# A change to a kernel

A Trainium2 kernel in Tile. Each change is traced through the code before it is run; then its result is given, and at the end why.

## The inputs

From the reference program:

~~~python
kernel_name = 'mk_prb_d2_jaxref_r4_6b225a'
~~~

The reference program's inputs, by name, type and shape:

~~~text
L0_attn_x: float32 [2, 2048, 256]
L0_attn_c_attn_w: float32 [256, 768]
L0_attn_c_attn_b: float32 [768]
L0_attn_c_proj_w: float32 [256, 256]
L0_attn_c_proj_b: float32 [256]
L0_ffn_ln_g: float32 [256]
L0_ffn_ln_b: float32 [256]
L0_ffn_abel_w: float32 [256, 256]
L0_ffn_abel_b: float32 [256]
L0_ffn_gate_w_moe: float32 [256, 8]
L0_ffn_gate_b_moe: float32 [8]
L0_ffn_w1: float32 [8, 256, 1024]
L0_ffn_b1: float32 [8, 1024]
L0_ffn_w2: float32 [8, 1024, 256]
L0_ffn_b2: float32 [8, 256]
L0_ffn_gens: float32 [3, 256, 256]
L0_ffn_mix_w: float32 [512, 1]
L0_ffn_mix_b: float32 [1]
L1_attn_in_proj_w: float32 [1024, 256]
L1_attn_conv_w: float32 [512, 1, 4]
L1_attn_conv_b: float32 [512]
L1_attn_x_proj_w: float32 [48, 512]
L1_attn_dt_proj_w: float32 [512, 16]
L1_attn_dt_proj_b: float32 [512]
L1_attn_A_log: float32 [512, 16]
L1_attn_D: float32 [512]
L1_attn_out_proj_w: float32 [256, 512]
L1_ffn_weight: float32 [256, 256]
L1_ffn_alpha: float32 [1]
L1_ffn_bias: float32 [256]
~~~

## The kernel

This version passes the check below. Parts that the changes do not touch are left out, as marked.

~~~python
from contextlib import ExitStack
import numpy as np
import concourse.bass as bass
import concourse.tile as tile
from concourse import mybir
from concourse.masks import make_identity
from concourse._compat import with_exitstack
F32 = mybir.dt.float32
AF = mybir.ActivationFunctionType
ALU = mybir.AluOpType
AX = mybir.AxisListType
PSUM = bass.MemoryType.PSUM
DRAM = bass.MemoryType.DRAM
P = 128
B = 2
S = 2048
D = 256
NT = B * S // P
TPB = S // P
CH = 512
H = 16
HS = 16
NG = 4
E = 8
# ... lines 25 to 30 left out
DI = 512
NB = DI // P
DS = 16
DC = 4
DR = 16
# ... lines 36 to 39 left out
SQUARINGS = 18
# ... lines 41 to 43 left out
def _place(table, sizes):
    at = 0
# ... lines 46 to 80 left out
def tile_model(ctx: ExitStack, tc: tile.TileContext, t, out):
    nc = tc.nc
    const = ctx.enter_context(tc.tile_pool(name="const", bufs=1))
# ... lines 84 to 87 left out
    def col(name):
        a, z = _COLS[name]
        return cols[:, a:z]
    def row(name):
        a, z = _ROWS[name]
        return rows[:, a:z]
    ident = const.tile([P, P], F32, name="ident")
# ... lines 95 to 97 left out
    xa = const.tile([P, NT, D], F32, name="xa")
# ... lines 99 to 105 left out
    def stats_of(pool, src, n, name):
        st = pool.tile([P, n, 6], F32, tag="st", name=f"st_{name}")
        mv = pool.tile([P, n, 2], F32, tag="mv", name=f"mv_{name}")
# ... lines 109 to 120 left out
    out_tiles = out.rearrange("(n p) d -> p n d", p=P)
    QT = CH // P
    NCH = NT // QT
    with ExitStack() as c0:
# ... lines 125 to 131 left out
        with tc.tile_pool(name="x1", bufs=1) as x1p:
            xn1T = x1p.tile([P, 2, B * S], F32, name="xn1T")
            with tc.tile_pool(name="pa", bufs=2) as pa, tc.tile_pool(
                name="pa_w", bufs=1
            ) as pa_w, tc.tile_pool(name="pa_ps", bufs=4, space=PSUM) as pa_ps, tc.tile_pool(
                name="pa_pg", bufs=1, space=PSUM
            ) as pa_pg, tc.tile_pool(name="pa_pa", bufs=3, space=PSUM) as pa_pa:
                for c in range(NCH):
                    xg = xa[:, c * QT : (c + 1) * QT, :]
# ... lines 141 to 148 left out
                for c in range(NCH):
                    xg = xa[:, c * QT : (c + 1) * QT, :]
                    mv = stats_of(pa, xg, QT, f"a{c}")
# ... lines 152 to 158 left out
                    for k in range(2):
# ... lines 160 to 167 left out
                        nc.scalar.activation(
# ... lines 169 to 171 left out
                            scale=col("ln_g")[:, k : k + 1],
                            bias=col("ln_b")[:, k : k + 1],
# ... lines 174 to 205 left out
                    nc.gpsimd.tensor_tensor(
                        xg, xg, row("b_proj").unsqueeze(1).to_broadcast([P, QT, D]), ALU.add
# ... lines 208 to 213 left out
                nc.vector.tensor_tensor(
                    lg, logits, row("gate_b").unsqueeze(1).to_broadcast([P, NT, E]), ALU.add
                )
            routes = route(tc, row, ones, lg, n2_d, x_d, keep, stage)
            attention(tc, t, col, row, ident, ones, xn1T, xa, rot)
        experts(tc, t, col, row, ident, xa, rot, ab_d, x_d, y_d, routes)
    state_space(tc, t, col, row, ident, ones, xa, out_tiles, stats_of, rstd_of)
def exponentials(tc, t, row, ident, ones, pool, ps_pool, rot):
# ... lines 222 to 224 left out
    for k in range(2):
        nc.gpsimd.tensor_copy(eye[:, k, k * P : (k + 1) * P], ident)
    def product(lt, r, name):
        ps = ps_pool.tile([P, 2, D], F32, tag="misc", name=name)
        for m in range(2):
            for k in range(2):
                nc.tensor.matmul(
                    ps[:, m, :],
                    lhsT=lt[:, k, m * P : (m + 1) * P],
                    rhs=r[:, k, :],
                    start=(k == 0),
                    stop=(k == 1),
                )
        return ps
    def transposed(r, tag, bufs, name):
        ps = ps_pool.tile([P, 2, D], F32, tag="misc", name=f"{name}_ps")
        for m in range(2):
            for k in range(2):
                nc.tensor.transpose(
                    ps[:, k, m * P : (m + 1) * P], r[:, m, k * P : (k + 1) * P], ident
                )
        rt = pool.tile([P, 2, D], F32, tag=tag, bufs=bufs, name=name)
        nc.scalar.copy(rt, ps)
        return rt
    left = None
    for g in range(3):
        a = pool.tile([P, 2, D], F32, tag="ga", bufs=1, name=f"ga{g}")
        nc.sync.dma_start(a, t["gens"][g])
        at = pool.tile([P, 2, D], F32, tag="gat", bufs=1, name=f"gat{g}")
        nc.sync.dma_start(at, t["gens_t"][g])
        ab = pool.tile([P, 2, D], F32, tag="r", bufs=2, name=f"ab{g}")
        nc.scalar.activation(ab, a, AF.Abs)
        ps = ps_pool.tile([P, 2, D], F32, tag="misc", name=f"nrm{g}")
# ... lines 258 to 261 left out
        yield
        on = pool.tile([P, SQUARINGS], F32, tag="on", bufs=1, name=f"on{g}")
        nc.vector.tensor_scalar(on, row("thr"), norm, None, ALU.is_lt)
# ... lines 265 to 268 left out
        scale = down[:, SQUARINGS - 1 : SQUARINGS]
# ... lines 270 to 276 left out
        yield
        nc.vector.tensor_scalar(at, at, scale, None, ALU.mult)
        nc.vector.tensor_scalar(a, a, scale, 1.0 / TERMS, ALU.mult, ALU.mult)
        r = pool.tile([P, 2, D], F32, tag="r", bufs=2, name=f"r{g}")
        nc.vector.tensor_tensor(r, a, eye, ALU.add)
        yield
        for k in range(TERMS - 1, 0, -1):
            ps = product(at, r, f"h{g}_{k}")
            r = pool.tile([P, 2, D], F32, tag="r", bufs=2, name=f"r{g}_{k}")
            nc.vector.scalar_tensor_tensor(r, ps, 1.0 / k, eye, ALU.mult, ALU.add)
            yield
        rt = transposed(r, "rt", 1, f"rt{g}")
        yield
        for i in range(SQUARINGS):
            j = SQUARINGS - 1 - i
            ps = product(rt, r, f"q{g}_{i}")
            keep = pool.tile([P, 2, D], F32, tag="ga", bufs=1, name=f"keep{g}_{i}")
            nc.scalar.activation(keep, r, AF.Copy, scale=off[:, j : j + 1])
            r = pool.tile([P, 2, D], F32, tag="r", bufs=2, name=f"r{g}_q{i}")
            nc.vector.scalar_tensor_tensor(r, ps, on[:, j : j + 1], keep, ALU.mult, ALU.add)
            yield
            if i < SQUARINGS - 1:
                rt = transposed(r, "rt", 1, f"rt{g}_{i}")
                yield
        if g == 0:
            left = transposed(r, "left", 1, "left0")
        elif g == 1:
            ps = product(r, left, "left1_ps")
            left = pool.tile([P, 2, D], F32, tag="left", bufs=1, name="left1")
            nc.scalar.copy(left, ps)
        else:
            ps = product(left, r, "rot_ps")
            nc.scalar.copy(rot, ps)
        yield
def attention(tc, t, col, row, ident, ones, xn1T, xa, rot):
    nc = tc.nc
    NJ = S // CH
    QT = CH // P
    HC = CH // 2
    BF = mybir.dt.bfloat16
    with ExitStack() as ctx:
        w = ctx.enter_context(tc.tile_pool(name="at_w", bufs=1))
        qk = ctx.enter_context(tc.tile_pool(name="at_qk", bufs=3))
        vp = ctx.enter_context(tc.tile_pool(name="at_v", bufs=2))
        pp = ctx.enter_context(tc.tile_pool(name="at_p", bufs=3))
        sm = ctx.enter_context(tc.tile_pool(name="at_s", bufs=2))
        ex = ctx.enter_context(tc.tile_pool(name="at_e", bufs=1))
        ps_s = ctx.enter_context(tc.tile_pool(name="at_ps", bufs=3, space=PSUM))
        ps_v = ctx.enter_context(tc.tile_pool(name="at_pv", bufs=1, space=PSUM))
        ps_m = ctx.enter_context(tc.tile_pool(name="at_pm", bufs=1, space=PSUM))
        wq = w.tile([P, 2, NG, P], F32, name="wq")
        nc.sync.dma_start(wq, t["wq"])
        wk = w.tile([P, 2, NG, P], F32, name="wk")
        nc.sync.dma_start(wk, t["wk"])
# ... lines 331 to 340 left out
        nc.gpsimd.tensor_copy(identb, ident)
        masks = []
        for step, name in ((1, "mask_qk"), (-1, "mask_kq")):
# ... lines 344 to 354 left out
            masks.append(mask)
# ... lines 356 to 358 left out
        for i in range(2):
            pl = w.tile([P, QT, NG, 32], F32, name=f"place{i}")
            nc.gpsimd.memset(pl, 0.0)
            places.append(pl)
        def project(b, g):
            u = f"{b}_{g}"
            qT = qk.tile([P, S], F32, tag="qT", name=f"qT_{u}")
            kT = qk.tile([P, S], F32, tag="kT", name=f"kT_{u}")
            made = {"qT": qT, "kT": kT}
            def steps():
                for c in range(NJ // 2):
                    for dst, wt, bias in ((qT, wq, "bq"), (kT, wk, "bk")):
                        ps = ps_s.tile([P, 2, CH], F32, tag="sc", name=f"{bias}_{u}_{c}")
                        for h in range(2):
                            at = b * S + (2 * c + h) * CH
                            for k in range(2):
                                nc.tensor.matmul(
                                    ps[:, h, :],
                                    lhsT=wt[:, k, g, :],
                                    rhs=xn1T[:, k, at : at + CH],
                                    start=(k == 0),
                                    stop=(k == 1),
                                )
                        nc.scalar.activation(
                            dst[:, 2 * c * CH : (2 * c + 2) * CH],
                            ps.rearrange("p h c -> p (h c)"),
                            AF.Identity,
                            bias=col(bias)[:, g : g + 1],
                        )
                        yield
            return made, steps()
        def project_v(b, g, made):
            u = f"{b}_{g}"
            v = made["v"] = vp.tile([P, TPB, NG, 32], F32, tag="v", name=f"v_{u}")
# ... lines 393 to 395 left out
            for i in range(TPB):
                at = b * S + i * P
                for k in range(2):
                    nc.tensor.matmul(
                        ps[:, i],
                        lhsT=xn1T[:, k, at : at + P],
# ... lines 402 to 405 left out
            bv = row("bv")[:, g * GW : (g + 1) * GW].rearrange("p (j i) -> p j i", i=HS)
            for j in range(NG):
                nc.vector.tensor_tensor(
                    v[:, :, j, 0:HS],
                    ps[:, :, j * HS : (j + 1) * HS],
                    bv[:, j : j + 1, :].to_broadcast([P, TPB, HS]),
                    ALU.add,
                )
        def maxima(b, g, made):
            qT, kT = made["qT"], made["kT"]
            for j in range(NJ):
                u = f"{b}_{g}_{j}"
                best = sm.tile([P, QT, NG, NJ], F32, tag="best", name=f"best_{u}")
                for i in range(QT):
                    qs = slice(j * CH + i * P, j * CH + (i + 1) * P)
                    for c in range(j + 1):
                        n = CH if c < j else (i + 1) * P
                        for pr in range(2):
                            ps = ps_s.tile([P, 2, CH], F32, tag="sc", name=f"m_{u}_{i}_{c}_{pr}")
# ... lines 425 to 445 left out
                            if (i, c, pr) == (QT - 1, j, 1):
# ... lines 447 to 450 left out
                                pt = ps_m.tile([P, CH], F32, tag="misc", name=f"mt_{u}")
                                for q in range(QT):
                                    nc.tensor.transpose(
                                        pt[:, q * P : (q + 1) * P],
                                        pl[:, q].rearrange("p j i -> p (j i)"),
                                        ident,
                                    )
                                js = slice(j * CH, (j + 1) * CH)
                                nc.vector.tensor_tensor(qT[:, js], qT[:, js], pt, ALU.add)
                            yield
        def attend(b, g, made, attn):
            qT, kT, v = made["qT"], made["kT"], made["v"]
# ... lines 463 to 476 left out
            def finish(j, pv):
                u = f"{b}_{g}_{j}"
                raw = sm.tile([P, 2, HC], F32, tag="raw", bufs=1, name=f"raw_{u}")
                nc.scalar.copy(raw, pv)
                tr = ps_m.tile([P, 2, 2, 2, 2, 32], F32, tag="misc", name=f"tr_{u}")
                for pr in range(2):
                    for k in range(2):
                        nc.tensor.transpose(
                            tr[:, pr, k].rearrange("p h f i -> p (h f i)"),
                            raw[:, pr, k * P : (k + 1) * P],
                            ident,
# ... lines 488 to 490 left out
                for pr in range(2):
                    for f in range(2):
                        n0 = 2 * f
                        c0 = (g * NG + 2 * pr) * HS
                        nc.vector.tensor_tensor(
                            attn[j][:, n0 : n0 + 2, c0 : c0 + 2 * HS].rearrange("p k (h i) -> p k h i", i=HS),
                            tr[:, pr, :, :, f, 0:HS],
                            inv[:, pr, :, :, f].unsqueeze(3).to_broadcast([P, 2, 2, HS]),
# ... lines 499 to 501 left out
            for j in range(NJ):
                if g == 0:
                    attn[j] = vp.tile([P, QT, D], F32, tag="attn", bufs=4, name=f"attn_{b}_{j}")
                pv = ps_v.tile([P, 2, HC], F32, tag="pv", name=f"pv_{b}_{g}_{j}")
                nc.tensor.matmul(
                    pv.rearrange("p a (b c) -> p (a b) c", c=P),
                    lhsT=zeros,
                    rhs=zeros.unsqueeze(1).to_broadcast([P, QT, P]),
# ... lines 510 to 512 left out
                for kb in range(QT * (j + 1)):
                    off = max(0, kb - QT * j) * P
                    for pr in (1, 0):
                        ps = ps_s.tile([P, 2, CH], F32, tag="sc", name=f"s_{b}_{g}_{j}_{kb}_{pr}")
                        pt = pp.tile([P, 2, CH], F32, tag="pt", name=f"p_{b}_{g}_{j}_{kb}_{pr}")
# ... lines 518 to 535 left out
                        nc.scalar.activation(
                            pt[:, :, off:CH], ps[:, :, off:CH], AF.Exp, scale=float(HS) ** -0.5
# ... lines 538 to 541 left out
                        yield
# ... lines 543 to 545 left out
                if g == NG - 1:
                    done.append(output(b, j, attn[j]))
        def output(b, j, attn):
            aT = sm.tile([P, 2, CH], F32, tag="aT", bufs=1, name=f"aT_{b}_{j}")
            for k in range(2):
                ps = ps_m.tile([P, CH], F32, tag="misc", name=f"aTp_{b}_{j}_{k}")
                for i in range(QT):
                    nc.tensor.transpose(
                        ps[:, i * P : (i + 1) * P], attn[:, i, k * P : (k + 1) * P], ident
                    )
                nc.scalar.copy(aT[:, k, :], ps)
                yield
            for c in range(2):
                po = ps_m.tile([P, 2, D], F32, tag="misc", name=f"po_{b}_{j}_{c}")
                for i in range(2):
                    at = (2 * c + i) * P
                    for k in range(2):
                        nc.tensor.matmul(
                            po[:, i, :],
                            lhsT=aT[:, k, at : at + P],
# ... lines 566 to 569 left out
                n0 = b * TPB + j * QT + 2 * c
                nc.vector.tensor_tensor(xa[:, n0 : n0 + 2, :], xa[:, n0 : n0 + 2, :], po, ALU.add)
                yield
        groups = [(b, g) for b in range(B) for g in range(NG)]
        rotate = exponentials(tc, t, row, ident, ones, ex, ps_m, rot)
        n_units = 2 * QT * NJ * (NJ + 1) // 2
        rot_every = len(groups) * n_units // (3 * (5 + TERMS - 1 + 2 * SQUARINGS))
        made, attn, done = {}, {}, []
        made[0], steps = project(*groups[0])
        for _ in steps:
            pass
        tick = 0
        for s in range(len(groups) + 1):
            ahead, first, second = iter(()), iter(()), iter(())
            if s + 1 < len(groups):
                made[s + 1], ahead = project(*groups[s + 1])
            if s < len(groups):
                first = maxima(*groups[s], made[s])
            if s > 0:
                second = attend(*groups[s - 1], made[s - 1], attn)
            if s < len(groups):
                project_v(*groups[s], made[s])
            for i in range(n_units):
                next(first, None)
                next(second, None)
                if i % (n_units // 6) == n_units // 12:
                    next(ahead, None)
                tick += 1
                if tick % rot_every == 0:
                    next(rotate, None)
                elif done and tick % rot_every == 1 and next(done[0], done) is done:
                    done.pop(0)
            for x in (first, second, ahead):
                for _ in x:
                    pass
        for x in (*done, rotate):
            for _ in x:
                pass
def route(tc, row, ones, lg, n2_d, x_d, keep, stage):
    nc = tc.nc
    full = [P, NT, E]
    wts = keep.tile([P, TOP, NT], F32, name="wts")
    slots = keep.tile([P, TOP, NT], mybir.dt.int32, name="slots")
    wrow = keep.tile([P, MT], mybir.dt.int32, name="wrow")
    who = keep.tile([P, MT], F32, name="who")
    with tc.tile_pool(name="rt", bufs=1) as gp, tc.tile_pool(name="rt_ps", bufs=1, space=PSUM) as pp:
        iota = row("iota").unsqueeze(1).to_broadcast(full)
        late = gp.tile([P, E], F32, name="late")
        nc.vector.tensor_scalar(late, row("iota"), float(E), None, ALU.add)
        late = late.unsqueeze(1).to_broadcast(full)
        tmp = gp.tile(full, F32, name="tmp")
        best, picks = [], []
        for i in range(TOP):
            m = gp.tile([P, NT], F32, name=f"best{i}")
            nc.vector.tensor_reduce(m, lg, AX.X, ALU.max)
            nc.vector.tensor_tensor(tmp, lg, m.unsqueeze(2).to_broadcast(full), ALU.is_equal)
            nc.vector.tensor_scalar(tmp, tmp, -float(E), None, ALU.mult)
            nc.vector.tensor_tensor(tmp, tmp, late, ALU.add)
            at = gp.tile([P, NT], F32, name=f"at{i}")
            nc.vector.tensor_reduce(at, tmp, AX.X, ALU.min)
            pick = gp.tile(full, F32, name=f"pick{i}")
            nc.vector.tensor_tensor(pick, iota, at.unsqueeze(2).to_broadcast(full), ALU.is_equal)
            best.append(m)
            picks.append(pick)
# ... lines 634 to 636 left out
        both = gp.tile(full, F32, name="both")
# ... lines 638 to 649 left out
        rank = pp.tile(full, F32, name="rank")
# ... lines 651 to 657 left out
        tot = pp.tile(full, F32, name="tot")
# ... lines 659 to 673 left out
        for i in range(KT // E):
            nc.vector.tensor_scalar(
                steps[:, i * E : (i + 1) * E], row("iota"), float(SL), float(i * E * SL), ALU.mult, ALU.add
            )
        over = gp.tile([P, E, KT], F32, name="over")
        nc.vector.tensor_tensor(
            over,
            upto[:, :, NT - 1 : NT].to_broadcast([P, E, KT]),
            steps.unsqueeze(1).to_broadcast([P, E, KT]),
            ALU.is_gt,
        )
        tiles = gp.tile([P, E], F32, name="tiles")
# ... lines 686 to 689 left out
        nc.vector.tensor_tensor(base, ends, tiles, ALU.subtract)
        nc.vector.tensor_scalar(base, base, float(SL), None, ALU.mult)
        place = gp.tile(full, F32, name="place")
        nc.vector.tensor_tensor(place, upto.rearrange("p e n -> p n e"), tot, ALU.subtract)
        nc.vector.tensor_tensor(place, place, rank, ALU.add)
        nc.vector.tensor_tensor(place, place, base.unsqueeze(1).to_broadcast(full), ALU.add)
        for i in range(TOP):
            nc.vector.tensor_tensor(tmp, place, picks[i], ALU.mult)
            at = gp.tile([P, NT], F32, name=f"slot{i}")
            nc.vector.tensor_reduce(at, tmp, AX.X, ALU.add)
            nc.vector.tensor_copy(slots[:, i, :], at)
# ... lines 701 to 703 left out
        nc.vector.tensor_tensor(
            past,
            ends[:, 0 : E - 1].unsqueeze(1).to_broadcast([P, MT, E - 1]),
            num.unsqueeze(2).to_broadcast([P, MT, E - 1]),
# ... lines 708 to 716 left out
        nc.vector.tensor_tensor(w2nd, best[1], best[0], ALU.subtract)
        nc.scalar.activation(w2nd, w2nd, AF.Exp)
# ... lines 719 to 721 left out
        for i in range(TOP):
            nc.vector.tensor_tensor(
                picks[i], picks[i], wts[:, i, :].unsqueeze(2).to_broadcast(full), ALU.mult
# ... lines 725 to 727 left out
    for n0 in range(0, NT, W):
        rows = stage.tile([P, W, D], F32, tag="rows", name=f"rows_{n0}")
        nc.sync.dma_start(rows, n2_d[:, n0 : n0 + W, :])
        for w in range(W):
            for i in range(TOP):
                nc.gpsimd.indirect_dma_start(
                    out=x_d[:, :],
                    out_offset=bass.IndirectOffsetOnAxis(
                        ap=slots[:, i, n0 + w : n0 + w + 1], axis=0
# ... lines 737 to 741 left out
def experts(tc, t, col, row, ident, xa, rot, ab_d, x_d, y_d, routes):
    nc = tc.nc
    wd, wts, slots, wrow, who = routes
    with ExitStack() as ctx:
        mp = ctx.enter_context(tc.tile_pool(name="mo", bufs=1))
# ... lines 747 to 750 left out
        nc.vector.tensor_tensor(
            hot,
            who.unsqueeze(2).to_broadcast([P, MT, E]),
            row("iota").unsqueeze(1).to_broadcast([P, MT, E]),
            ALU.is_equal,
        )
        b1 = col("b1").rearrange("p (e f) -> p f e", f=NF)
        part = mp.tile([P, MT, E], F32, name="part")
        for f in range(NF):
            nc.vector.tensor_tensor(
                part, hot, b1[:, f : f + 1, :].to_broadcast([P, MT, E]), ALU.mult
            )
            nc.vector.tensor_reduce(b1s[:, :, f], part, AX.X, ALU.add)
        with ExitStack() as c1:
            wp = c1.enter_context(tc.tile_pool(name="mo_w", bufs=3))
            hp = c1.enter_context(tc.tile_pool(name="mo_h", bufs=2))
            ps_x = c1.enter_context(tc.tile_pool(name="mo_px", bufs=2, space=PSUM))
            ps_h = c1.enter_context(tc.tile_pool(name="mo_ph", bufs=4, space=PSUM))
            ps_o = c1.enter_context(tc.tile_pool(name="mo_po", bufs=2, space=PSUM))
            w1v = t["w1"].rearrange("e p k f -> (e p) (k f)")
            w2v = t["w2"].rearrange("e p f d -> (e p) (f d)")
            for i in range(MT):
# ... lines 773 to 781 left out
                xg = hp.tile([P, 2, D], F32, tag="xg", name=f"xg_{i}")
                nc.sync.dma_start(
                    xg, x_d[i * SL : (i + 1) * SL, :].rearrange("(h p) d -> p h d", p=P)
                )
                px = ps_x.tile([P, 2, SL], F32, tag="x", name=f"px_{i}")
                for k in range(2):
                    for h in range(2):
                        nc.tensor.transpose(
                            px[:, k, h * P : (h + 1) * P], xg[:, h, k * P : (k + 1) * P], ident
                        )
                xT = hp.tile([P, 2, SL], F32, tag="xT", name=f"xT_{i}")
                for k in range(2):
                    nc.vector.tensor_scalar(
                        xT[:, k, :],
                        px[:, k, :],
                        col("ln_g")[:, k : k + 1],
                        col("ln_b")[:, k : k + 1],
# ... lines 799 to 802 left out
                for f in range(NF):
                    ph = ps_h.tile([P, SL], F32, tag="h", name=f"h_{i}_{f}")
# ... lines 805 to 812 left out
                    nc.scalar.activation(hT[:, f, :], ph, AF.Gelu, bias=b1s[:, i, f : f + 1])
# ... lines 814 to 828 left out
        with ExitStack() as c2:
            gp = c2.enter_context(tc.tile_pool(name="mo_y", bufs=4))
            fp = c2.enter_context(tc.tile_pool(name="mo_f", bufs=2))
            ps_f = c2.enter_context(tc.tile_pool(name="mo_pf", bufs=5, space=PSUM))
            ps_t = c2.enter_context(tc.tile_pool(name="mo_pt", bufs=3, space=PSUM))
            pb = ps_t.tile([P, 2, E], F32, tag="t", name="b2T_ps")
            for k in range(2):
                nc.tensor.transpose(pb[:, k, :], b2[:, k * P : (k + 1) * P], ident[0:E, 0:E])
# ... lines 837 to 844 left out
            for n0 in range(0, NT, W):
                ys = []
                for i in range(TOP):
                    y = gp.tile([P, W, D], F32, tag="y", name=f"y_{n0}_{i}")
                    for w in range(W):
                        nc.gpsimd.indirect_dma_start(
# ... lines 851 to 853 left out
                            in_offset=bass.IndirectOffsetOnAxis(
                                ap=slots[:, i, n0 + w : n0 + w + 1], axis=0
                            ),
                        )
                    ys.append(y)
                mo = fp.tile([P, W, D], F32, tag="mo", name=f"mo_{n0}")
                for w in range(W):
                    nc.scalar.activation(
                        mo[:, w, :], ys[0][:, w, :], AF.Copy, scale=wts[:, 0, n0 + w : n0 + w + 1]
                    )
                    nc.vector.scalar_tensor_tensor(
                        mo[:, w, :],
                        ys[1][:, w, :],
                        wts[:, 1, n0 + w : n0 + w + 1],
# ... lines 868 to 871 left out
                moT = fp.tile([P, 2, W * P], F32, tag="moT", name=f"moT_{n0}")
                for k in range(2):
                    pt = ps_t.tile([P, W * P], F32, tag="t", name=f"moT_{n0}_{k}")
                    for w in range(W):
                        nc.tensor.transpose(
                            pt[:, w * P : (w + 1) * P], mo[:, w, k * P : (k + 1) * P], ident
                        )
                    nc.scalar.copy(moT[:, k, :], pt)
                pw = ps_t.tile([E, W * P], F32, tag="t", name=f"wT_{n0}")
                for w in range(W):
                    nc.tensor.transpose(pw[:, w * P : (w + 1) * P], wd[:, n0 + w, :], ident)
                wT = fp.tile([E, W * P], F32, tag="wT", name=f"wTs_{n0}")
                nc.vector.tensor_copy(wT, pw)
                both = fp.tile([P, W, 2, D], F32, tag="both", name=f"both_{n0}")
                nc.sync.dma_start(both[:, :, 0, :], ab_d[:, n0 : n0 + W, :])
                for c in range(W // 2):
                    pn = ps_f.tile([P, 2, D], F32, tag="f", name=f"pn_{n0}_{c}")
# ... lines 889 to 892 left out
                                pn[:, i, :],
                                lhsT=moT[:, k, w * P : (w + 1) * P],
                                rhs=rot[:, k, :],
                                start=(k == 0),
                                stop=False,
                            )
                        nc.tensor.matmul(
                            pn[:, i, :], lhsT=wT[:, w * P : (w + 1) * P], rhs=b2r, start=False, stop=True
                        )
                    nc.vector.tensor_copy(both[:, 2 * c : 2 * c + 2, 1, :], pn)
                mixed = fp.tile([P, W, 2 * D], F32, tag="mixed", name=f"mixed_{n0}")
                nc.vector.tensor_tensor(
                    mixed,
                    both.rearrange("p w s d -> p w (s d)"),
                    row("mix_w").unsqueeze(1).to_broadcast([P, W, 2 * D]),
                    ALU.mult,
                )
                g = fp.tile([P, W], F32, tag="g", name=f"g_{n0}")
                nc.vector.tensor_reduce(g, mixed, AX.X, ALU.add)
                nc.scalar.activation(g, g, AF.Sigmoid, bias=row("mix_b"))
                diff = fp.tile([P, W, D], F32, tag="diff", name=f"diff_{n0}")
                nc.gpsimd.tensor_tensor(diff, both[:, :, 1, :], both[:, :, 0, :], ALU.subtract)
                nc.vector.tensor_tensor(diff, diff, g.unsqueeze(2).to_broadcast([P, W, D]), ALU.mult)
                nc.gpsimd.tensor_tensor(diff, diff, both[:, :, 0, :], ALU.add)
                nc.vector.tensor_tensor(xa[:, n0 : n0 + W, :], xa[:, n0 : n0 + W, :], diff, ALU.add)
def state_space(tc, t, col, row, ident, ones, xa, out_tiles, stats_of, rstd_of):
    nc = tc.nc
# ... lines 920 to 934 stand in the diff
        nc.sync.dma_start(w_x, t["x_proj"])
        w_dt = w.tile([DR, DI], F32, name="w_dt")
        nc.sync.dma_start(w_dt, t["dt_proj"])
        w_out = w.tile([P, NB, D], F32, name="w_out")
        nc.sync.dma_start(w_out, t["out_proj"])
# ... lines 940 to 946 stand in the diff
        part = w.tile([P, 1], F32, name="part")
        nc.vector.tensor_reduce(part, tern, AX.XY, ALU.add)
        ps = ps_m.tile([P, 1], F32, tag="mm", name="absum")
        nc.tensor.matmul(ps, lhsT=ones, rhs=part, start=True, stop=True)
        lim = w.tile([P, 2], F32, name="lim")
        nc.vector.tensor_scalar(lim[:, 0:1], ps, 1.0 / (D * D), 0.7, ALU.mult, ALU.mult)
        nc.vector.tensor_scalar(lim[:, 1:2], lim[:, 0:1], -1.0, None, ALU.mult)
        nc.vector.tensor_scalar(tern, wt, lim[:, 0:1], None, ALU.is_gt)
# ... lines 955 to 961 stand in the diff
            xg = xa[:, c * QT : (c + 1) * QT, :]
            for i in range(QT):
                nc.vector.bn_stats(st[:, i, :], xg[:, i, :])
                nc.vector.bn_aggr(mv[:, i, :], st[:, i, :])
            r = w.tile([P, QT], F32, name=f"r3_{c}")
# ... lines 967 to 973 stand in the diff
            cr = w.tile([P, DS, NB], F32, name=f"carry{b}")
            nc.gpsimd.memset(cr, 0.0)
            carry.append(cr)
# ... lines 977 to 1127 stand in the diff
def _columns(v):
    return np.ascontiguousarray(v.reshape(-1, P).T)
def _layout(i):
    f = {k: np.ascontiguousarray(v) for k, v in i.items()}
    dt = f["L0_attn_x"].dtype
    a = {"x": f["L0_attn_x"].reshape(B * S, D)}
    qkv, qkv_b = f["L0_attn_c_attn_w"], f["L0_attn_c_attn_b"]
    def spread(w):
        o = np.zeros((w.shape[0], NG, NG, 32), dt)
        o[..., :HS] = w.reshape(-1, NG, NG, HS)
        return o.reshape(-1, NG * P)
    a["wq"] = _blocks(spread(qkv[:, :D])).reshape(P, 2, NG, P)
    a["wk"] = _blocks(spread(qkv[:, D : 2 * D])).reshape(P, 2, NG, P)
    a["wv"] = _blocks(qkv[:, 2 * D :])
    a["w_proj"] = _blocks(np.ascontiguousarray(spread(np.ascontiguousarray(f["L0_attn_c_proj_w"].T)).T))
    bk = spread(qkv_b[None, D : 2 * D]).reshape(NG, NG, 32)
    bk[:, :, HS] = 1.0
    a["abel_w"] = _blocks(f["L0_ffn_abel_w"])
    a["gate_w"] = _blocks(f["L0_ffn_gate_w_moe"])
    a["w1"] = np.ascontiguousarray(f["L0_ffn_w1"].reshape(E, 2, P, DF).transpose(0, 2, 1, 3))
    a["w2"] = np.ascontiguousarray(f["L0_ffn_w2"].reshape(E, NF, P, D).transpose(0, 2, 1, 3))
    a["b2"] = f["L0_ffn_b2"]
    gens = f["L0_ffn_gens"]
    a["gens"] = np.ascontiguousarray(gens.reshape(3, 2, P, D).transpose(0, 2, 1, 3))
    a["gens_t"] = np.ascontiguousarray(gens.transpose(0, 2, 1).reshape(3, 2, P, D).transpose(0, 2, 1, 3))
    a["in_proj"] = _blocks(f["L1_attn_in_proj_w"].T)
    a["x_proj"] = _blocks(f["L1_attn_x_proj_w"].T)
    a["dt_proj"] = np.ascontiguousarray(f["L1_attn_dt_proj_w"].T)
    a["out_proj"] = _blocks(f["L1_attn_out_proj_w"].T)
    a["weight"] = _blocks(f["L1_ffn_weight"].T)
    cols = {
# ... lines 1159 to 1163 left out
        "conv_w": _blocks(f["L1_attn_conv_w"].reshape(DI, DC)).reshape(P, -1),
        "conv_b": _columns(f["L1_attn_conv_b"]),
        "dt_b": _columns(f["L1_attn_dt_proj_b"]),
# ... lines 1167 to 1169 left out
    rows = {
# ... lines 1171 to 1176 left out
        "bias": f["L1_ffn_bias"],
# ... lines 1178 to 1184 left out
def kernel(**inputs):
# ... lines 1186 to 1193 left out
    out = nc.dram_tensor("out_x", (B * S, D), F32, kind="ExternalOutput").ap()
# ... lines 1195 to 1197 left out
    return r.results[0]["out_x"].reshape(B, S, D)
~~~

## The check

Each version is built for the chip and then run in the instruction-level simulator with its race detector on. The run must end, and the outputs must be finite and agree with the reference within bounds. A version can fail by a data race, a semaphore race, a deadlock, NaN or inf, wrong values, a read of memory that it has not written, or a refusal by the build. The simulator fills memory that was never written with NaN and refuses most reads of bytes that still belong to an earlier tile. Tile gives a tile its slot at its first write; tiles of one tag take their slots in the order in which the code first writes them, while other ready work may be reordered; a deadlock over slots is found when the kernel is built.

## Change 1, to the kernel above

~~~diff
--- before.py
+++ after.py
@@ -920,15 +920,18 @@
     NC = S // CH
     QT = CH // P
     NPER = 2
+    full = [P, NB, CH]
     with ExitStack() as ctx:
         w = ctx.enter_context(tc.tile_pool(name="ss_w", bufs=1))
         one = ctx.enter_context(tc.tile_pool(name="ss_1", bufs=1))
         two = ctx.enter_context(tc.tile_pool(name="ss_2", bufs=2))
         bcp = ctx.enter_context(tc.tile_pool(name="ss_bc", bufs=2))
-        wk = ctx.enter_context(tc.tile_pool(name="ss_k", bufs=5))
+        wk = ctx.enter_context(tc.tile_pool(name="ss_k", bufs=2))
         dr = ctx.enter_context(tc.tile_pool(name="ss_d", bufs=2, space=DRAM))
         ps_y = ctx.enter_context(tc.tile_pool(name="ss_py", bufs=1, space=PSUM))
-        ps_m = ctx.enter_context(tc.tile_pool(name="ss_pm", bufs=4, space=PSUM))
+        ps_a = ctx.enter_context(tc.tile_pool(name="ss_pa", bufs=2, space=PSUM))
+        ps_b = ctx.enter_context(tc.tile_pool(name="ss_pb", bufs=1, space=PSUM))
+        ps_m = ctx.enter_context(tc.tile_pool(name="ss_pm", bufs=1, space=PSUM))
         w_in = w.tile([P, 2, 2 * DI], F32, name="w_in")
         nc.sync.dma_start(w_in, t["in_proj"])
         w_x = w.tile([P, NB, DR + 2 * DS], F32, name="w_x")
@@ -940,7 +943,10 @@
         a_neg = w.tile([P, NB * DS], F32, name="a_neg")
         nc.scalar.activation(a_neg, col("a_log"), AF.Exp)
         nc.vector.tensor_scalar(a_neg, a_neg, -1.0, None, ALU.mult)
-        wt = w.tile([P, 2, D], F32, name="wt")
+        taps = w.tile([P, NB * DC, P], F32, name="taps")
+        for k in range(NB * DC):
+            nc.vector.tensor_scalar(taps[:, k, :], ident, col("conv_w")[:, k : k + 1], None, ALU.mult)
+        wt = one.tile([P, 2, D], F32, tag="k", name="wt")
         nc.sync.dma_start(wt, t["weight"])
         tern = w.tile([P, 2, D], F32, name="tern")
         nc.scalar.activation(tern, wt, AF.Abs)
@@ -955,7 +961,7 @@
         nc.vector.tensor_scalar(wt, wt, lim[:, 1:2], None, ALU.is_lt)
         nc.vector.tensor_tensor(tern, tern, wt, ALU.subtract)
         nc.vector.tensor_scalar(tern, tern, row("alpha"), None, ALU.mult)
-        mvs, rs = [], []
+        nms, rs = [], []
         for c in range(NT // QT):
             mv = w.tile([P, QT, 2], F32, name=f"mv3_{c}")
             st = one.tile([P, QT, 6], F32, tag="st", bufs=2, name=f"st3_{c}")
@@ -967,7 +973,9 @@
             nc.vector.tensor_scalar(r, mv[:, :, 1], EPS, None, ALU.add)
             nc.scalar.activation(r, r, AF.Sqrt)
             nc.vector.reciprocal(r, r)
-            mvs.append(mv)
+            nm = w.tile([P, QT], F32, name=f"nm3_{c}")
+            nc.vector.scalar_tensor_tensor(nm, mv[:, :, 0], -1.0, r, ALU.mult, ALU.mult)
+            nms.append(nm)
             rs.append(r)
         carry, tail = [], []
         for b in range(B):
@@ -977,151 +985,207 @@
             tl = w.tile([P, NB, DC - 1], F32, name=f"tail{b}")
             nc.gpsimd.memset(tl, 0.0)
             tail.append(tl)
-        def work(name):
-            return wk.tile([P, NB, CH], F32, tag="wk", name=name)
-        for c in range(NC):
-            for b in range(B):
-                u = f"{b}_{c}"
-                g = b * NC + c
-                n0 = g * QT
-                xg = xa[:, n0 : n0 + QT, :]
-                n3 = one.tile([P, QT, D], F32, tag="n3", name=f"n3_{u}")
+        def project(m, xnT, name):
+            ps = ps_m.tile([P, CH], F32, tag="mm", name=name)
+            for k in range(2):
+                nc.tensor.matmul(
+                    ps,
+                    lhsT=w_in[:, k, m * P : (m + 1) * P],
+                    rhs=xnT[:, k, :],
+                    start=(k == 0),
+                    stop=(k == 1),
+                )
+            return ps
+        def before(c, b, m_):
+            u = f"{b}_{c}"
+            g = b * NC + c
+            n0 = g * QT
+            xg = xa[:, n0 : n0 + QT, :]
+            n3 = one.tile([P, QT, D], F32, tag="k", name=f"n3_{u}")
+            for i in range(QT):
+                nc.scalar.activation(
+                    n3[:, i, :],
+                    xg[:, i, :],
+                    AF.Identity,
+                    scale=rs[g][:, i : i + 1],
+                    bias=nms[g][:, i : i + 1],
+                )
+            nc.gpsimd.tensor_tensor(
+                xg, xg, row("bias").unsqueeze(1).to_broadcast([P, QT, D]), ALU.add
+            )
+            yield
+            xnT = m_["xnT"] = two.tile([P, 2, CH], F32, tag="xnT", bufs=3, name=f"xnT_{u}")
+            for k in range(2):
+                ps = ps_m.tile([P, CH], F32, tag="mm", name=f"tr_{u}_{k}")
                 for i in range(QT):
-                    nc.vector.tensor_scalar(
-                        n3[:, i, :],
-                        xg[:, i, :],
-                        mvs[g][:, i, 0:1],
-                        rs[g][:, i : i + 1],
-                        ALU.subtract,
-                        ALU.mult,
+                    nc.tensor.transpose(
+                        ps[:, i * P : (i + 1) * P], n3[:, i, k * P : (k + 1) * P], ident
                     )
-                nc.gpsimd.tensor_tensor(
-                    xg, xg, row("bias").unsqueeze(1).to_broadcast([P, QT, D]), ALU.add
-                )
-                xnT = two.tile([P, 2, CH], F32, tag="xnT", name=f"xnT_{u}")
-                for k in range(2):
-                    ps = ps_m.tile([P, CH], F32, tag="mm", name=f"tr_{u}_{k}")
-                    for i in range(QT):
-                        nc.tensor.transpose(
-                            ps[:, i * P : (i + 1) * P], n3[:, i, k * P : (k + 1) * P], ident
-                        )
-                    nc.scalar.copy(xnT[:, k, :], ps)
-                xr = one.tile([P, NB, CH + DC - 1], F32, tag="xr", name=f"xr_{u}")
-                nc.gpsimd.tensor_copy(xr[:, :, 0 : DC - 1], tail[b])
-                zs = two.tile([P, NB, CH], F32, tag="zs", name=f"zs_{u}")
-                for m in range(2 * NB):
-                    ps = ps_m.tile([P, CH], F32, tag="mm", name=f"in_{u}_{m}")
+                nc.scalar.copy(xnT[:, k, :], ps)
+                yield
+            xr = one.tile([P, NB, CH + DC - 1], F32, tag="xr", name=f"xr_{u}")
+            nc.gpsimd.tensor_copy(xr[:, :, 0 : DC - 1], tail[b])
+            for m in range(NB):
+                nc.scalar.copy(xr[:, m, DC - 1 :], project(m, xnT, f"in_{u}_{m}"))
+                yield
+            xs = m_["xs"] = two.tile(full, F32, tag="xs", name=f"xs_{u}")
+            for m in range(NB):
+                ps = ps_m.tile([P, CH], F32, tag="mm", name=f"cv_{u}_{m}")
+                for k in range(DC):
+                    nc.tensor.matmul(
+                        ps,
+                        lhsT=taps[:, m * DC + k, :],
+                        rhs=xr[:, m, k : k + CH],
+                        start=(k == 0),
+                        stop=(k == DC - 1),
+                    )
+                nc.scalar.activation(xs[:, m, :], ps, AF.Identity, bias=col("conv_b")[:, m : m + 1])
+                yield
+            nc.gpsimd.tensor_copy(tail[b], xr[:, :, CH:])
+            nc.scalar.activation(xs, xs, AF.Silu)
+            yield
+            ps = ps_m.tile([DR + 2 * DS, CH], F32, tag="mm", name=f"xp_{u}")
+            for m in range(NB):
+                nc.tensor.matmul(
+                    ps, lhsT=w_x[:, m, :], rhs=xs[:, m, :], start=(m == 0), stop=(m == NB - 1)
+                )
+            xp = m_["xp"] = two.tile([DR + 2 * DS, CH], F32, tag="xp", name=f"xp_sb_{u}")
+            nc.scalar.copy(xp, ps)
+            c_d = m_["c_d"] = dr.tile([DS, CH], F32, tag="c_d", name=f"c_d_{u}")
+            nc.sync.dma_start(c_d, xp[DR + DS :, :])
+            yield
+            dt = m_["dt"] = two.tile(full, F32, tag="dt", name=f"dt_{u}")
+            for m in range(NB):
+                ps = ps_m.tile([P, CH], F32, tag="mm", name=f"dt_{u}_{m}")
+                nc.tensor.matmul(
+                    ps, lhsT=w_dt[:, m * P : (m + 1) * P], rhs=xp[0:DR, :], start=True, stop=True
+                )
+                nc.scalar.activation(
+                    dt[:, m, :], ps, AF.Identity, bias=col("dt_b")[:, m : m + 1]
+                )
+                yield
+            dx = m_["dx"] = two.tile(full, F32, tag="dx", name=f"dx_{u}")
+            s1, s2 = dx, one.tile(full, F32, tag="k", name=f"s2_{u}")
+            nc.scalar.activation(s1, dt, AF.Abs)
+            nc.scalar.activation(s1, s1, AF.Exp, scale=-1.0)
+            nc.scalar.activation(s2, s1, AF.Identity, bias=1.0)
+            yield
+            nc.vector.scalar_tensor_tensor(s1, s2, 1.0, s1, ALU.subtract, ALU.subtract)
+            nc.scalar.activation(s2, s2, AF.Ln)
+            yield
+            nc.gpsimd.tensor_tensor(s2, s2, s1, ALU.subtract)
+            yield
+            nc.vector.scalar_tensor_tensor(dt, dt, 0.0, s2, ALU.max, ALU.add)
+            yield
+            nc.gpsimd.tensor_tensor(dx, dt, xs, ALU.mult)
+            yield
+        def after(c, b, m_, y, zs):
+            u = f"{b}_{c}"
+            n0 = (b * NC + c) * QT
+            xs, xnT = m_["xs"], m_["xnT"]
+            for m in range(NB):
+                nc.vector.scalar_tensor_tensor(
+                    xs[:, m, :], xs[:, m, :], col("d")[:, m : m + 1], y[:, m, :], ALU.mult, ALU.add
+                )
+            yield
+            nc.gpsimd.tensor_tensor(zs, xs, zs, ALU.mult)
+            yield
+            yield
+            for h in range(2):
+                ps = ps_m.tile([P, 2, D], F32, tag="mm", name=f"out_{u}_{h}")
+                for i in range(2):
+                    ts = slice((2 * h + i) * P, (2 * h + i + 1) * P)
                     for k in range(2):
                         nc.tensor.matmul(
-                            ps,
-                            lhsT=w_in[:, k, m * P : (m + 1) * P],
-                            rhs=xnT[:, k, :],
-                            start=(k == 0),
-                            stop=(k == 1),
-                        )
-                    if m < NB:
-                        nc.scalar.copy(xr[:, m, DC - 1 :], ps)
-                    else:
-                        nc.scalar.activation(zs[:, m - NB, :], ps, AF.Silu)
-                cv = work(f"cv_{u}")
-                for m in range(NB):
-                    cw = col("conv_w")[:, m * DC : (m + 1) * DC]
-                    nc.vector.tensor_scalar(
-                        cv[:, m, :],
-                        xr[:, m, 0:CH],
-                        cw[:, 0:1],
-                        col("conv_b")[:, m : m + 1],
-                        ALU.mult,
-                        ALU.add,
-                    )
-                    for k in range(1, DC):
-                        nc.vector.scalar_tensor_tensor(
-                            cv[:, m, :], xr[:, m, k : k + CH], cw[:, k : k + 1], cv[:, m, :], ALU.mult, ALU.add
-                        )
-                nc.gpsimd.tensor_copy(tail[b], xr[:, :, CH:])
-                xs = two.tile([P, NB, CH], F32, tag="xs", name=f"xs_{u}")
-                nc.scalar.activation(xs, cv, AF.Silu)
-                ps = ps_m.tile([DR + 2 * DS, CH], F32, tag="mm", name=f"xp_{u}")
+                            ps[:, i, :], lhsT=xnT[:, k, ts], rhs=tern[:, k, :], start=(k == 0), stop=False
+                        )
+                    for m in range(NB):
+                        nc.tensor.matmul(
+                            ps[:, i, :],
+                            lhsT=zs[:, m, ts],
+                            rhs=w_out[:, m, :],
+                            start=False,
+                            stop=(m == NB - 1),
+                        )
+                ns = slice(n0 + 2 * h, n0 + 2 * h + 2)
+                nc.vector.tensor_tensor(xa[:, ns, :], xa[:, ns, :], ps, ALU.add)
+                yield
+            nc.sync.dma_start(out_tiles[:, n0 : n0 + QT, :], xa[:, n0 : n0 + QT, :])
+        def gate(u, m_, zs):
+            for m in range(NB):
+                nc.scalar.copy(zs[:, m, :], project(NB + m, m_["xnT"], f"z_{u}_{m}"))
+                yield
+            nc.scalar.activation(zs, zs, AF.Silu)
+            yield
+        units = [(c, b) for c in range(NC) for b in range(B)]
+        made = {}
+        for _ in before(*units[0], made):
+            pass
+        outputs = iter(())
+        for at, (c, b) in enumerate(units):
+            m_ = made
+            made, upcoming = {}, iter(())
+            if at + 1 < len(units):
+                upcoming = before(*units[at + 1], made)
+            u = f"{b}_{c}"
+            dt, dx, xp = m_["dt"], m_["dx"], m_["xp"]
+            def product(n):
+                bb = ps_b.tile([P, CH], F32, tag="b", name=f"bb_{u}_{n}")
+                nc.tensor.matmul(
+                    bb,
+                    lhsT=ident[0 : DR + DS, DR + n : DR + n + 1].to_broadcast([DR + DS, P]),
+                    rhs=xp[0 : DR + DS, :],
+                    start=True,
+                    stop=True,
+                )
+                uh = wk.tile(full, F32, tag="uh", name=f"uh_{u}_{n}")
+                nc.vector.tensor_tensor(uh, dx, bb.unsqueeze(1).to_broadcast(full), ALU.mult)
+                return uh
+            def summed(y, n, hh):
                 for m in range(NB):
                     nc.tensor.matmul(
-                        ps, lhsT=w_x[:, m, :], rhs=xs[:, m, :], start=(m == 0), stop=(m == NB - 1)
+                        y[:, m, :], lhsT=ident, rhs=hh[:, m, :], start=(n == 0), stop=(n == DS - 1)
                     )
-                xp = two.tile([DR + 2 * DS, CH], F32, tag="xp", name=f"xp_sb_{u}")
-                nc.vector.tensor_copy(xp, ps)
-                bc_d = dr.tile([2 * DS, CH], F32, tag="bc_d", name=f"bc_d_{u}")
-                nc.sync.dma_start(bc_d, xp[DR:, :])
-                dt = two.tile([P, NB, CH], F32, tag="dt", name=f"dt_{u}")
+            bc = last = y = zs = None
+            gating = iter(())
+            uh = product(0)
+            for n in range(DS):
+                if n % NPER == 0:
+                    bc = bcp.tile([P, NPER, CH], F32, tag="bc", name=f"bc_{u}_{n}")
+                    nc.sync.dma_start(bc, m_["c_d"][n : n + NPER, :].partition_broadcast(P))
+                hh = wk.tile(full, F32, tag="hh", bufs=3, name=f"hh_{u}_{n}")
                 for m in range(NB):
-                    ps = ps_m.tile([P, CH], F32, tag="mm", name=f"dt_{u}_{m}")
-                    nc.tensor.matmul(
-                        ps, lhsT=w_dt[:, m * P : (m + 1) * P], rhs=xp[0:DR, :], start=True, stop=True
+                    k = m * DS + n
+                    da = ps_a.tile([P, CH], F32, tag="da", name=f"da_{u}_{n}_{m}")
+                    nc.scalar.activation(da, dt[:, m, :], AF.Exp, scale=a_neg[:, k : k + 1])
+                    nc.vector.tensor_tensor_scan(
+                        hh[:, m, :], da, uh[:, m, :], carry[b][:, n, m : m + 1], ALU.mult, ALU.add
                     )
-                    nc.scalar.activation(
-                        dt[:, m, :], ps, AF.Identity, bias=col("dt_b")[:, m : m + 1]
-                    )
-                s1, s2 = work(f"s1_{u}"), work(f"s2_{u}")
-                nc.vector.scalar_tensor_tensor(s1, dt, -1.0, dt, ALU.mult, ALU.max)
-                nc.scalar.activation(s1, s1, AF.Exp, scale=-1.0)
-                nc.vector.tensor_scalar(s2, s1, 1.0, None, ALU.add)
-                nc.vector.scalar_tensor_tensor(s1, s2, 1.0, s1, ALU.subtract, ALU.subtract)
-                nc.scalar.activation(s2, s2, AF.Ln)
-                nc.vector.tensor_tensor(s2, s2, s1, ALU.subtract)
-                nc.vector.scalar_tensor_tensor(dt, dt, 0.0, s2, ALU.max, ALU.add)
-                dx = two.tile([P, NB, CH], F32, tag="dx", name=f"dx_{u}")
-                nc.gpsimd.tensor_tensor(dx, dt, xs, ALU.mult)
-                y = ps_y.tile([P, NB, CH], F32, tag="y", name=f"y_{u}")
-                bc = None
-                for n in range(DS):
-                    if n % NPER == 0:
-                        bc = bcp.tile([P, 2, NPER, CH], F32, tag="bc", name=f"bc_{u}_{n}")
-                        nc.sync.dma_start(
-                            bc,
-                            bc_d.rearrange("(s n) c -> s n c", s=2)[:, n : n + NPER, :].partition_broadcast(P),
-                        )
-                    i = n % NPER
-                    full = [P, NB, CH]
-                    da, uh = work(f"da_{u}_{n}"), work(f"uh_{u}_{n}")
-                    for m in range(NB):
-                        nc.scalar.activation(
-                            da[:, m, :], dt[:, m, :], AF.Exp, scale=a_neg[:, m * DS + n : m * DS + n + 1]
-                        )
-                    nc.vector.tensor_tensor(uh, dx, bc[:, 0, i : i + 1, :].to_broadcast(full), ALU.mult)
-                    hh = work(f"hh_{u}_{n}")
-                    for m in range(NB):
-                        nc.vector.tensor_tensor_scan(
-                            hh[:, m, :], da[:, m, :], uh[:, m, :], carry[b][:, n, m : m + 1], ALU.mult, ALU.add
-                        )
-                    nc.scalar.copy(carry[b][:, n, :], hh[:, :, CH - 1])
-                    nc.gpsimd.tensor_tensor(hh, hh, bc[:, 1, i : i + 1, :].to_broadcast(full), ALU.mult)
-                    for m in range(NB):
-                        nc.tensor.matmul(
-                            y[:, m, :], lhsT=ident, rhs=hh[:, m, :], start=(n == 0), stop=(n == DS - 1)
-                        )
-                yg = work(f"yg_{u}")
-                for m in range(NB):
-                    nc.vector.scalar_tensor_tensor(
-                        yg[:, m, :], xs[:, m, :], col("d")[:, m : m + 1], y[:, m, :], ALU.mult, ALU.add
-                    )
-                nc.gpsimd.tensor_tensor(yg, yg, zs, ALU.mult)
-                for h in range(2):
-                    ps = ps_m.tile([P, 2, D], F32, tag="mm", name=f"out_{u}_{h}")
-                    for i in range(2):
-                        at = slice((2 * h + i) * P, (2 * h + i + 1) * P)
-                        for k in range(2):
-                            nc.tensor.matmul(
-                                ps[:, i, :], lhsT=xnT[:, k, at], rhs=tern[:, k, :], start=(k == 0), stop=False
-                            )
-                        for m in range(NB):
-                            nc.tensor.matmul(
-                                ps[:, i, :],
-                                lhsT=yg[:, m, at],
-                                rhs=w_out[:, m, :],
-                                start=False,
-                                stop=(m == NB - 1),
-                            )
-                    ns = slice(n0 + 2 * h, n0 + 2 * h + 2)
-                    nc.vector.tensor_tensor(xa[:, ns, :], xa[:, ns, :], ps, ALU.add)
-                nc.sync.dma_start(out_tiles[:, n0 : n0 + QT, :], xg)
+                if n + 1 < DS:
+                    uh = product(n + 1)
+                nc.gpsimd.tensor_copy(carry[b][:, n, :], hh[:, :, CH - 1])
+                nc.gpsimd.tensor_tensor(
+                    hh, hh, bc[:, n % NPER : n % NPER + 1, :].to_broadcast(full), ALU.mult
+                )
+                next(outputs, None)
+                if n == 0:
+                    y = ps_y.tile(full, F32, tag="y", name=f"y_{u}")
+                else:
+                    summed(y, n - 1, last)
+                last = hh
+                if n == 8:
+                    zs = one.tile(full, F32, tag="zs", name=f"zs_{u}")
+                    gating = gate(u, m_, zs)
+                next(gating, None)
+                for _ in range(2):
+                    next(upcoming, None)
+            summed(y, DS - 1, last)
+            for x in (gating, upcoming):
+                for _ in x:
+                    pass
+            outputs = after(c, b, m_, y, zs)
+        for _ in outputs:
+            pass
 def _blocks(a):
     k, m = a.shape
     return np.ascontiguousarray(a.reshape(k // P, P, m).transpose(1, 0, 2))
~~~

### Trace

1. The hunks, in order.
   - Pools: `wk` bufs 5 to 2; new PSUM pools `ps_a` (2) and `ps_b` (1); `ps_m` 4 to 1; `full` hoisted.
   - Setup: new `taps` [128,16,128]; `wt` moves to pool `one`, tag "k".
   - Statistics: `nms` replaces `mvs`, with one `nm3_` tile per group.
   - Main loop: rewritten as generators `before`, `gate`, `after`. Convolution moves to TensorE, `da` to PSUM, B rows come from a selecting matmul, C rows go through `c_d`. Tags: k, xnT (3), xr, xs, xp, dt, dx, zs (1), uh (2), hh (3), bc, da, b, mm, y.

2. PSUM banks. `y` is [128,4,512] F32, 8 KiB per partition, 4 banks. `da` takes 2, `bb` 1, `mm` 1. The sum is 8 of 8. Every `mm` tile, [P,CH], [P,2,D], [48,CH] or [P,1], fits one bank. Each matmul writes 512 columns or fewer inside one bank.

3. SBUF against the passing version. `taps` +8 KiB; xnT +4; tag "k" is 8 (largest user `s2`) against n3's 4, so +4; `wt` −2; zs 16 to 8, so −8; bc 2×8 to 2×4 KiB, so −8. `wk` was 5×8=40 and is now uh 2×8 plus hh 3×8=40. The `nm` tiles are tiny. The net is about −2 KiB, so space closes.

4. Normalisation. `nm = mv[:, :, 0] * -1.0 * r`, then Identity with `scale=rs`, `bias=nms` gives r·x − mean·r, the old result. `nm` is written after the reciprocal of `r`. The gpsimd bias add on `xg` follows the reads by `n3`, in program order, and Tile tracks that WAR.

5. Can one slot for tag "k" block? The order is wt, n3_0, s2_0, n3_1, s2_1. `wt` is last read by the `tern` subtract, before unit 0. `n3` is last read in the k=1 transposes, before `s2` is first written. `s2` is last read by `scalar_tensor_tensor(dt, dt, 0.0, s2, ...)`, before the next unit's n3. No overlap.

6. Convolution. `taps[:, m*DC+k, :]` is ident times conv_w column m*DC+k, which matches `reshape(P, -1)` of [P,NB,DC]. The diagonal is symmetric, so lhsT.T equals it. rhs `xr[:, m, k : k + CH]` reaches at most column 514 of 515. Columns 0..2 come from `tail[b]` and 3..514 from the copies, all before the first cv matmul. The bias is added once, then Silu. `tail[b]` takes `xr[:, :, CH:]`, 3 columns, before the next unit rewrites xr. The same b returns two units later with its own tail. This agrees with the old sum.

7. The B row. lhsT is `ident[0:32, 16+n]` repeated 128 times and rhs is `xp[0:32]`. The only 1 is at partition 16+n, so each output partition receives xp row 16+n, the B row. At n=0 that is row 16, at n=15 row 31. C is `xp[DR + DS :]`, rows 32..47, 16 rows as in `c_d`. Is a zero-step stationary operand legal? It is one start partition with a single element step of 0, expressible in the step/count encoding; fp32 weights take no fast-load form. xp rows 0..31 are written by `nc.scalar.copy(xp, ps)`. `bc` reads `c_d[n : n + 2]`, indexed by n%2. Last trips are n=14 and 15.

8. Operands by engine. GpSimd touches xg, the `bias` row, tail, xr, s2, s1, dx, dt, xs, zs, carry, hh and bc, all SBUF. VectorE PSUM inputs: uh has only `bb`, the scan only `da`, the xs update only `y`, the xa update only `ps`; each is one, as the Trainium skill's PSUM page requires. ScalarE writes `da` in fp32, a 4-byte dtype. All vector SBUF inputs start at partition 0, so the quadrant hang does not arise.

9. Softplus. `s1` is `dx`'s tile: Abs, then Exp(−|dt|). s2=1+s1; s1=(s2−1)−s1; s2=ln(s2)−s1; dt=max(dt,0)+s2. s1 is last read by the gpsimd subtract, before `dx` is rewritten. The float `bias=1.0` on Identity is a builder matter with nothing printed against it.

10. Scheduling of a unit. `before` yields 1 (n3), 2 (xnT), 4 (in), 4 (cv), 1 (Silu), 1 (xp), 4 (dt), 5 (softplus and dx), which is 22. The loop offers 32 advances and then drains. `made` is the same dict passed into `before`, so it is full when it becomes `m_`. `gate` gets u and zs as arguments, so late binding does not reach it.

11. Slots while units overlap, loop u.
    - y, one slot: `next(outputs, None)` at n=0 makes `after(u−1)` read y(u−1) in full; y(u) is first written at n=1 by `summed(y, 0, last)`.
    - xs, two: xs(u−1) is last read on the second advance of `after`, at n=1. xs(u+1) is first written on the 8th advance of `before`, at n=3.
    - xnT, three: u−1, u and u+1 live. `after(u−1)` finishes its matmuls at n=4, before loop u+1 asks for another.
    - zs, one: zs(u−1) is last read at n=4; zs(u) is first written at n=8 and finished at n=12.
    - dt, dx, xp, two: the u−1 users ended in loop u−1.
    No first write precedes in code the last access of the tile it displaces.

12. `ps_m` with one slot is shared by three generators. Does any yield fall between a write and its reader? In `before`, each group ends with a scalar copy or activation before the yield. In `gate`, the copy wraps `project`. In `after`, the xa add precedes the yield. Every mm tile is closed before another opens, so this is slow but not circular.

13. The scan chain. uh(n) and uh(n+1) have two slots; `product(n + 1)` comes after the scans of uh(n). hh(n) and hh(n−1) are live, with three slots. `da` is consumed per m. The scan reads `carry[b][:, n, m]`; the gpsimd copy of `hh[:, :, CH - 1]` comes before the in-place multiply, so the raw state is saved. `summed` lags by one: at n=1 it sends 0 with start, at n=8 it sends 7, and after the loop it sends 15 with stop. Each m has its own bank, so start clears no neighbour.

14. Output. zs = (xs·d + y)·silu(z), with z from blocks NB+m as before. The out matmuls sum tern then w_out, start at k=0, stop at m=3. The i=0 group is complete before i=1 starts in the same bank. The DMA of xa follows both adds, on the sixth advance (n=5), and the final drain covers the last unit.

15. Weighing. No step leaves a fault. The riskiest new access is the single `y` slot reused between units. It is closed by `next(outputs, None)` standing before the `if n == 0` branch and the first `summed` at n=1. The residual doubt is builder acceptance of the broadcast lhsT and the float bias. The forecast is a pass.

Verdict before the run: it passes the check (chance of passing: 87 in 100).

### Result

The version passed the check. It also gave the right result on a Trainium2 chip.

## Why change 1 passed

A near version deadlocked:

~~~text
DeadlockException: Deadlock detected!
Tile xr_1_1_18032 (needed by I-18033, InstTensorCopy from kernel.py::1027) is waiting for a slot of tag 'xr' of pool 'ss_1' (bufs=1); all of that tag's slots are held by xr_0_1_17499.
Tile tr_0_1_1_17493 (needed by I-17494, InstMatmult from kernel.py::1021) is waiting for a slot of tag 'mm' of pool 'ss_pm' (bufs=1); all of that tag's slots are held by tr_0_1_0_17463.
Tile xnT_0_1_17462 (needed by I-17468, InstTensorCopy from kernel.py::1024) is waiting for a slot of tag 'xnT' of pool 'ss_2' (bufs=2); all of that tag's slots are held by xnT_0_0_16837, xnT_1_0_16959.
[cut]
~~~

From that version to this one:

~~~diff
--- before.py
+++ after.py
@@ -926,5 +926,5 @@
         one = ctx.enter_context(tc.tile_pool(name="ss_1", bufs=1))
         two = ctx.enter_context(tc.tile_pool(name="ss_2", bufs=2))
-        bcp = ctx.enter_context(tc.tile_pool(name="ss_bc", bufs=3))
+        bcp = ctx.enter_context(tc.tile_pool(name="ss_bc", bufs=2))
         wk = ctx.enter_context(tc.tile_pool(name="ss_k", bufs=2))
         dr = ctx.enter_context(tc.tile_pool(name="ss_d", bufs=2, space=DRAM))
@@ -1015,5 +1015,5 @@
             )
             yield
-            xnT = m_["xnT"] = two.tile([P, 2, CH], F32, tag="xnT", name=f"xnT_{u}")
+            xnT = m_["xnT"] = two.tile([P, 2, CH], F32, tag="xnT", bufs=3, name=f"xnT_{u}")
             for k in range(2):
                 ps = ps_m.tile([P, CH], F32, tag="mm", name=f"tr_{u}_{k}")
@@ -1108,5 +1108,4 @@
                             stop=(m == NB - 1),
                         )
-                yield
                 ns = slice(n0 + 2 * h, n0 + 2 * h + 2)
                 nc.vector.tensor_tensor(xa[:, ns, :], xa[:, ns, :], ps, ALU.add)
~~~

The code and the builder's message decide this. A tile's first write must not wait for a slot that frees only through work needing a slot the waiter's own input holds.

The easiest place to break is loop u, where `after(u−1)`, unit u and `before(u+1)` overlap. `before` advances twice per n, so `xnT` of u+1 is first written at n=0. `after(u−1)` reads its own `xnT` only in the out matmuls at n=3 and n=4. Three units therefore need `xnT` at once, and `bufs=3` gives three slots.

The near version had two. Its message shows `xnT_0_1` waiting on `xnT_0_0` and `xnT_1_0`, while `tr_0_1_0` holds the only `mm` slot. That tile's reader is the copy into `xnT_0_1`. The out matmuls that would release `xnT_0_0` need the same `mm` slot, so the cycle closes. The message does not print that last link; it follows from the code. The waits on `xr` and `tr_0_1_1` stand behind it.

In this version each `mm` tile is also read before its generator yields. The other slots come out in order: `y` is read at n=0 and rewritten at n=1, and `zs` is last read at n=4 and rewritten at n=8.

The trace in hindsight. The forecast was right. Step 11 decided it: "xnT, three: u−1, u and u+1 live", with the out matmuls done at n=4, is what the near version lacked. Step 12 added that no `mm` tile stays open across a yield. The advance counts (22 of 32 offered), the xs write on the 8th advance and the −2 KiB net all recount correctly. Step 15 named the `y` slot as the riskiest access, whereas the near run broke at `xnT` together with `mm`. The result settles both doubts left in step 15: the builder took the broadcast `lhsT` and the float `bias=1.0`, and the chip run gave the right result with them.

To carry over. When a unit's tail, its body and the next unit's head are interleaved, count for each shared tag how many units hold a tile between first write and last read. Then check that the reader which would free a slot does not itself need a one-slot PSUM tag held by the waiter's input.
